# A change to a kernel

A Trainium2 kernel in Tile. Each change is traced through the code before it is run; then its result is given, and at the end why.

## The kernel

This version passes the check below. Parts that the changes do not touch are left out, as marked.

~~~python
import math
from contextlib import ExitStack
import numpy as np
import concourse.bass as bass
import concourse.tile as tile
from concourse import mybir
from concourse._compat import with_exitstack
from concourse.bass import ts
from concourse.masks import make_identity
F32 = mybir.dt.float32
U32 = mybir.dt.uint32
I32 = mybir.dt.int32
AF = mybir.ActivationFunctionType
ALU = mybir.AluOpType
AX = mybir.AxisListType
P = 128
EPS = 1e-5
GOLDEN_CENTER = 1.0 / math.e
GOLDEN_LOWER = float(np.float32(0.5 - math.log(4.0 / 3.0)))
Z_LOWER = math.log(GOLDEN_LOWER / (1.0 - GOLDEN_LOWER))
@with_exitstack
def xattn_ffn_kernel(
# ... lines 23 to 31 left out
):
    nc = tc.nc
    B, S, D = x.shape
    INNER = Wq.shape[1]
    DH = 128
    H = INNER // DH
    HID = W1.shape[0]
    E = Wg.shape[0]
    I = Wg.shape[2]
    DC = D // P
    TC = S // P
    HC = HID // P
    IC = I // P
    J = 2 * S
    JC = J // P
    NT = B * TC
    QB = 32
    QP = P // QB
    QS0 = DH ** -0.5
    QS1 = 1.0 / math.sqrt(D)
    const = ctx.enter_context(tc.tile_pool(name="const", bufs=1))
    keep = ctx.enter_context(tc.tile_pool(name="keep", bufs=1))
    small = ctx.enter_context(tc.tile_pool(name="small", bufs=4))
    wk = ctx.enter_context(tc.tile_pool(name="work_c", bufs=1))
    psum = ctx.enter_context(tc.tile_pool(name="psum", bufs=2, space=bass.MemoryType.PSUM))
    dram = ctx.enter_context(tc.tile_pool(name="dram", bufs=3, space=bass.MemoryType.DRAM))
    def mm_tile(n, name):
        return psum.tile([P, n], F32, tag="mm", bufs=6, name=name, padded_shape=[P, 512])
    DONE = object()
# ... lines 61 to 63 left out
    def mm(out, lhsT, rhs, **kw):
        nc.tensor.matmul(out, lhsT, rhs, **kw)
        Clock.pe += max(0.38, 1.667e-3 * math.prod(out.shape[1:]))
    def turned(out, in_, identity):
        nc.tensor.transpose(out, in_, identity)
        Clock.pe += 0.11
    class Job:
        def __init__(self, units):
            self.units, self.ready, self.done = units, 0.0, False
        def unit(self):
            wait = next(self.units, DONE)
            if wait is DONE:
                self.done = True
            else:
                self.ready = Clock.pe + (wait or 0.0)
    line = []
    def apart(ins, group, others=()):
        for g in (group, *others):
            tc.declare_no_dep(
                ins.ins, group=g, reason="rows of one group go to different places"
            )
        tc.add_to_no_dep_group(group, ins.ins)
        nc.gpsimd.nop()
    def gap(least=0.8, stand=0.0):
        t = Clock.pe
        while Clock.pe - t < least:
            line[:] = [j for j in line if not j.done]
            if not line:
                return
            job = next((j for j in line if j.ready <= Clock.pe), None)
            if job is None:
                soon = min(j.ready for j in line)
                if soon > Clock.pe + stand:
                    return
                Clock.pe = soon
                continue
            job.unit()
        line[:] = [j for j in line if not j.done]
    ctx.enter_context(tc.manual_schedule())
    ident = const.tile([P, P], F32, name="ident")
    make_identity(nc, ident)
    mhalf = const.tile([P, TC], F32, name="mhalf")
    nc.gpsimd.memset(mhalf, -0.5)
    c_off = const.tile([P, 1], F32, name="c_off")
    nc.gpsimd.memset(c_off, 0.5 - GOLDEN_CENTER)
    before = const.tile([P, E, E], F32, name="before")
    nc.gpsimd.memset(before, 1.0)
    nc.gpsimd.affine_select(
        out=before, in_=before, compare_op=ALU.is_gt, fill=0.0,
        base=0, pattern=[[1, E], [-1, E]], channel_multiplier=0,
    )
    ones = const.tile([P, P], F32, name="ones")
    nc.gpsimd.memset(ones, 1.0)
    below = const.tile([P, P], F32, name="below")
    nc.gpsimd.memset(below, 1.0)
    nc.gpsimd.affine_select(
        out=below, in_=below, compare_op=ALU.is_gt, fill=0.0,
        base=0, pattern=[[1, P]], channel_multiplier=-1,
    )
    PARTS = (10, 6)
    NTOKS = [n * S for n in PARTS]
    CAPS = [n // 2 for n in NTOKS]
    number = const.tile([P, NT], F32, name="number")
    from_end = const.tile([P, NT], F32, name="from_end")
    next_slot = const.tile([P, 2, E], F32, name="next_slot")
    limit = const.tile([P, 2, E], F32, name="limit")
    def numbers(to, pattern, base, by_row):
        nc.gpsimd.iota(
            to, pattern=pattern, base=base, channel_multiplier=by_row,
            allow_small_or_imprecise_dtypes=True,
        )
# ... lines 135 to 145 left out
    N_FIRST = 6
    cvecs, at = [], {}
    def load_vectors(part, engine):
        n_rows = sum(v.shape[0] // P for _, v in part)
        k = len(cvecs)
        rows = wk.tile(
            [n_rows, P], F32, tag=("yp", "q1T")[k], name=f"rows_{k}",
            padded_shape=[n_rows, (D, DC * S)[k]],
        )
        cvecs.append(const.tile([P, n_rows], F32, name=f"cvec_{k}"))
        r = 0
        for key, v in part:
            n = v.shape[0] // P
            engine.dma_start(rows[r : r + n, :], v.rearrange("(n p) -> n p", p=P))
            at[key] = (k, r)
            r += n
        return rows
    def turn_vectors(k, rows):
        n_rows = cvecs[k].shape[1]
        vec_ps = mm_tile(P, f"vec_ps_{k}")
        turned(vec_ps[:, :n_rows], rows, ident[:n_rows, :n_rows])
        nc.vector.tensor_copy(cvecs[k], vec_ps[:, :n_rows])
    def col(key, i):
        k, r = at[key]
        return cvecs[k][:, r + i : r + i + 1]
    bq_s = const.tile([P, H], F32, name="bq_s")
    def row_everywhere(v, name):
        t = const.tile([P, v.shape[0]], F32, name=name)
        nc.sync.dma_start(t, v.partition_broadcast(P))
        return t
    W1T = keep.tile([P, DC, HID], F32, name="W1T")
    W2T = keep.tile([P, HC, D], F32, name="W2T")
    M1 = keep.tile([P, DC, D], F32, name="M1")
    u1 = keep.tile([P, DC], F32, name="u1")
    g1 = keep.tile([P, D], F32, name="g1")
    g0 = keep.tile([P, 1], F32, name="g0")
    WvT = keep.tile([P, DC, D], F32, name="WvT")
    Wr_sb = keep.tile([P, DC, E], F32, name="Wr_sb")
    ROW = D + E + 1
    slots_d = [
        dram.tile([E * n, ROW], F32, tag=f"slots_d{k}", bufs=1, name=f"slots_d_{k}")
# ... lines 187 to 189 left out
    def ln_stats(src, tag):
        st = small.tile([P, TC, 6], F32, tag=f"st{tag}", bufs=2, name=f"st_{tag}")
        mv = small.tile([P, TC, 2], F32, tag=f"mv{tag}", bufs=2, name=f"mv_{tag}")
        for c in range(TC):
            nc.vector.bn_stats(st[:, c, :], src[:, c, :])
            nc.vector.bn_aggr(mv[:, c, :], st[:, c, :])
        return mv
    def ln_rstd(mv, tag):
        rs = small.tile([P, TC], F32, tag=f"rs{tag}", bufs=2, name=f"rs_{tag}")
        nc.gpsimd.tensor_scalar(rs, mv[:, :, 1], EPS, None, ALU.add)
        nc.gpsimd.tensor_tensor(rs, rs, mhalf, ALU.pow)
        return rs
    def ln_apply(dst, src, mv, rs):
        for c in range(TC):
            nc.vector.tensor_scalar(
                dst[:, c, :], src[:, c, :], mv[:, c, 0:1], rs[:, c : c + 1],
                ALU.subtract, ALU.mult,
            )
    def tr_tile(name):
        return mm_tile(4 * P, name).rearrange("p (a t) -> p a t", t=P)
    def transposed(src, name):
        t = tr_tile(name)
        for d in range(DC):
            for c in range(TC):
                turned(t[:, d * TC + c, :], src[:, c, ts(d, P)], ident)
        return t.rearrange("p (d c) t -> p d (c t)", d=DC)
    def to_blocks(pool, src, C, tag, bufs, name, most=None):
        tb = pool.tile(
            [P, C * D], F32, tag=tag, bufs=bufs, name=name, padded_shape=[P, most or C * D]
        )
        tb = tb.rearrange("p (m d c s) -> p m d c s", m=QP, d=DC, c=C)
        for c in range(C):
            nc.vector.transpose(
                tb.rearrange("p m d c s -> p d m c s")[:, :, :, c, :],
                src[:, c, 0:D].rearrange("p (d m r) -> p d m r", d=DC, m=QP),
            )
        hop = dram.tile([P, QP, DC * C * QB], F32, tag=f"{tag}{C}", name=f"hop_{name}")
        nc.sync.dma_start(hop, tb.rearrange("p m d c s -> p m (d c s)"))
        return hop
    def from_blocks(dst, hop):
        from_ = hop.rearrange("(a r) m f -> m r a f", r=QB)
        for m in range(QP):
            nc.sync.dma_start(dst[ts(m, QB)].rearrange("r a d c s -> r a (d c s)"), from_[m])
    def in_order(t):
        return t.rearrange("p a d c s -> p d c a s")
    SENT, LANDED = 6.5, 7.5
    def plus_row(x_b, row):
        nc.gpsimd.tensor_tensor(
            x_b, x_b, row.unsqueeze(1).to_broadcast([P, TC, D]), ALU.add
        )
    def advance(gen):
        return gen is not None and next(gen, DONE) is not DONE
    def drain(gen):
        while advance(gen):
            pass
    HG = H // 2
    NI = HID // D
    NA = D // NI
    behind_exp, behind_fetch = [], []
    lasting = {}
    def chain(b, A, behind):
        x_b, outT, cT = A.xs[b], A.outT[b], A.ctxT[b]
        def stats(c, tag, mv):
            st = small.tile([P, 6], F32, tag=f"st{tag}", bufs=2, name=f"st_{tag}_{b}_{c}")
            nc.vector.bn_stats(st, x_b[:, c, :])
            nc.vector.bn_aggr(mv[:, c, :], st)
        def mv_tile(tag):
            return small.tile([P, TC, 2], F32, tag=f"mv{tag}", bufs=2, name=f"mv_{tag}_{b}")
        hopped = b < B - 2
        def raw_tile(tag, name):
            return wk.tile([P, QP, DC, TC, QB], F32, tag=tag, name=name)
        def turned_tile(src, tag, name):
            t = wk.tile([P, DC, S], F32, tag=tag, bufs=1, name=name)
            nc.scalar.copy(t, transposed(src, f"{name}_p"))
            return t
        mv = mv_tile("b")
        for c in range(TC):
            px = mm_tile(D, f"px_{b}_{c}")
            for h in range(H):
                mm(px, outT[h][:, ts(c, P)], A.Wo[:, h, :], start=(h == 0), stop=(h == H - 1))
                if h == H // 2 - 1:
                    yield
            nc.vector.tensor_tensor(x_b[:, c, :], px, x_b[:, c, :], ALU.add)
            stats(c, "b", mv)
            if c < TC - 1:
                yield
        A.projected.add(b)
        rs = ln_rstd(mv, "b")
        yield 2.5
        while behind is not None and b - 1 not in A.fed:
            yield 0.4
        y = wk.tile([P, TC, D], F32, tag="y", name=f"yb_{b}")
        ln_apply(y, x_b, mv, rs)
        yp = wk.tile([32, NI, NA], F32, tag="yp", name=f"yp_{b}")
        nc.vector.tensor_copy(yp, y[0:32, 0, :].rearrange("p (a c) -> p c a", c=NI))
        if hopped:
            hop = to_blocks(wk, y, TC, "tbc", 1, f"yb_{b}_b")
        ev_d = dram.tile([2 * NI, D], F32, tag="ev_d", name=f"ev_d_{b}")
        nc.sync.dma_start(ev_d[0:NI, :], y[1 : 2 * NI : 2, 0, :])
        nc.sync.dma_start(
            ev_d[NI : 2 * NI, :], yp[1 + 2 * NI : 4 * NI : 2, :, :].rearrange("p c a -> p (c a)")
        )
        ev = wk.tile([P, 2 * NI, D], F32, tag="ev", name=f"ev_{b}")
        landed = []
        def rows_everywhere(half):
            nc.sync.dma_start(
                ev[:, ts(half, NI)].rearrange("p n d -> p (n d)"),
                ev_d[ts(half, NI)].rearrange("n d -> (n d)").partition_broadcast(P),
            )
            landed.append(Clock.pe + 8.0)
        behind_fetch.extend([lambda: rows_everywhere(0), lambda: rows_everywhere(1)])
        plus_row(x_b, lasting["b2"])
        if hopped:
            yield SENT
            yTb = raw_tile("yT", f"ybT_{b}")
            from_blocks(yTb, hop)
            yT, latents = in_order(yTb), yTb[:, 0, :, 0, :]
            there = Clock.pe + LANDED
        else:
            yield 2.2
            yT = latents = turned_tile(y, "yT", f"ybT_{b}")
            there = Clock.pe + 2.5
        while not landed:
            yield 0.2
        yield max(landed[0], there) - Clock.pe
        while behind is not None and b - 1 not in A.fed_forward:
            yield 0.4
        od = wk.tile([P, DC, 2 * NI], F32, tag="od", name=f"od_{b}")
        nc.vector.tensor_scalar(
            od, latents[:, :, 2 : 2 + 4 * NI : 2], lasting["scale"], None, ALU.mult
        )
        W1e = wk.tile([P, DC, NI, D], F32, tag="W1e", name=f"W1e_{b}")
        W2e = wk.tile([P, NI, DC, D], F32, tag="W2e", name=f"W2e_{b}")
        def w1_rows(i):
            for d in range(DC):
                nc.vector.scalar_tensor_tensor(
                    W1e[:, d, i, :], ev[:, i, :], od[:, d, i : i + 1], W1T[:, d, ts(i, D)],
                    ALU.mult, ALU.add,
                )
        def w2_block(c):
            for d in range(DC):
                nc.gpsimd.tensor_tensor(
                    W2e[:, c, d, :].rearrange("p (i a) -> p i a", i=NI),
                    ev[:, NI : 2 * NI, c * NA : (c + 1) * NA],
                    od[:, d, NI : 2 * NI].unsqueeze(2).to_broadcast([P, NI, NA]),
                    ALU.mult,
                )
        def w2_add(c):
            nc.vector.tensor_tensor(
                W2e[:, c].rearrange("p d o -> p (d o)"), W2e[:, c].rearrange("p d o -> p (d o)"),
                W2T[:, DC * c : DC * (c + 1), :].rearrange("p d o -> p (d o)"), ALU.add,
            )
        w1_rows(0)
        w1_rows(1)
        yield 6.0
        hT = wk.tile([P, HC, S], F32, tag="hT", name=f"hT_{b}")
        for k in range(HC):
            ph = mm_tile(S, f"ph_{b}_{k}")
            for d in range(DC):
                mm(
                    ph, W1e[:, d].rearrange("p i a -> p (i a)")[:, ts(k, P)], yT[:, d],
                    start=(d == 0), stop=(d == DC - 1),
                )
            nc.vector.tensor_scalar(hT[:, k, :], ph, col("b1", k), None, ALU.add)
            if k % 2 == 1:
                i = k // 2
                if i + 2 < NI:
                    w1_rows(i + 2)
                yield 1.0
        A.fed.add(b)
        done = []
        def gelu():
            flat_h = hT.rearrange("p k t -> p (k t)")
            nc.scalar.activation(flat_h, flat_h, AF.Gelu)
            done.append(Clock.pe + 6.8)
            Clock.act_free = Clock.pe + 8.1
        behind_exp.append(gelu)
        while len(landed) < 2:
            yield 0.2
        yield landed[1] - Clock.pe
        for c in range(NI):
            w2_block(c)
            yield 1.7
            w2_add(c)
# ... lines 374 to 378 left out
        for c in range(TC):
            pf = mm_tile(D, f"pf_{b}_{c}")
            for k in range(HC):
                mm(pf, hT[:, k, ts(c, P)], W2r[:, k, :], start=(k == 0), stop=(k == HC - 1))
                if k == HC // 2 - 1:
                    yield
            nc.vector.tensor_tensor(x_b[:, c, :], pf, x_b[:, c, :], ALU.add)
            stats(c, "q", mv)
            if c < TC - 1:
                yield
        A.fed_forward.add(b)
        rs = ln_rstd(mv, "q")
        yield 2.5
        while behind is not None and not behind.done:
            yield 0.4
        y = wk.tile([P, TC, D], F32, tag="y", name=f"yc_{b}")
        ln_apply(y, x_b, mv, rs)
        plus_row(x_b, lasting["bv1"])
        if hopped:
            hop = to_blocks(wk, y, TC, "tbc", 1, f"yc_{b}_b")
        pr = wk.tile([P, TC, S], F32, tag="pr1", name=f"pr1_{b}")
        rc = small.tile([P, TC], F32, tag="rc", bufs=2, name=f"rc_{b}")
        sent = Clock.pe + SENT
        yield
        v1 = wk.tile([P, TC, D], F32, tag="v1", name=f"v1_{b}")
        for m in range(TC):
            pv = mm_tile(D, f"pv1_{b}_{m}")
            for d in range(DC):
                mm(pv, cT[:, d, ts(m, P)], WvT[:, d, :], start=(d == 0), stop=(d == DC - 1))
            evict(v1[:, m, :], pv, None, None)
            yield
        if hopped:
            yield sent - Clock.pe
            yTc = raw_tile("raw_c", f"ycT_{b}")
            from_blocks(yTc, hop)
            there, yTc = Clock.pe + LANDED + 1.5, in_order(yTc)
        else:
            yTc = turned_tile(y, "raw_c", f"ycT_{b}")
            there = Clock.pe + 2.5
        for c in range(TC):
            nc.vector.tensor_tensor_reduce(
                out=pr[:, c, :], in0=y[:, c, :], in1=g1, op0=ALU.mult, op1=ALU.add,
                scale=1.0, scalar=g0, accum_out=rc[:, c : c + 1],
            )
        yield there - Clock.pe
        q1T = wk.tile([P, DC, S], F32, tag="q1T", name=f"q1T_{b}")
# ... lines 425 to 433 left out
        sums = []
        for c in range(TC):
            sc = mm_tile(S, f"sc1_{b}_{c}")
            for m in range(DC):
                mm(sc, q1T[:, m, ts(c, P)], cT[:, m, :], start=(m == 0), stop=(m == DC - 1))
            nm = small.tile([P, 1], F32, tag="nm1", name=f"nm1_{b}_{c}")
            nc.vector.tensor_reduce(nm, sc, AX.X, ALU.max)
            nc.vector.tensor_tensor(nm, nm, rc[:, c : c + 1], ALU.add)
            nc.vector.tensor_tensor(nm, rc[:, c : c + 1], nm, ALU.subtract)
            sm = small.tile([P, 1], F32, tag="sm1", name=f"sm1_{b}_{c}")
            nc.scalar.activation(pr[:, c, :], sc, AF.Exp, bias=nm, accum_out=sm)
            sums.append(sm)
        yield 3.0
        if hopped:
            hop = to_blocks(wk, pr, TC, "tbc", 1, f"pr1_{b}_b")
            yield SENT
            raw = raw_tile("raw_c", f"pr1T_{b}")
            from_blocks(raw, hop)
            yield LANDED
            pT = wk.tile([P, TC, S], F32, tag="pT1", bufs=1, name=f"pT1_{b}")
            for m in range(TC):
                evict(pT[:, m, :], in_order(raw)[:, m], None, None)
            yield 4.0
        else:
            pT = turned_tile(pr, "pT1", f"pT1_{b}")
            yield 2.5
        mv = mv_tile("d")
        for c in range(TC):
            ri = small.tile([P, 1], F32, tag="ri1", name=f"ri1_{b}_{c}")
            nc.vector.reciprocal(ri, sums[c])
            po = mm_tile(D, f"po1_{b}_{c}")
            for m in range(TC):
                mm(po, pT[:, m, ts(c, P)], v1[:, m, :], start=(m == 0), stop=(m == TC - 1))
            nc.vector.scalar_tensor_tensor(
                x_b[:, c, :], po, ri, x_b[:, c, :], ALU.mult, ALU.add
            )
            stats(c, "d", mv)
        rs = ln_rstd(mv, "d")
        nc.sync.dma_start(out[b].rearrange("(c p) d -> p c d", p=P), x_b)
        yield 2.8 if b < B - 1 else 6.0
        while b >= 2 and not A.tails[b - 2].done:
            yield 0.4
        row = A.row[b] = wk.tile([P, TC, ROW], F32, tag="row", bufs=2, name=f"row_{b}")
        ln_apply(row[:, :, 0:D], x_b, mv, rs)
        nc.vector.tensor_copy(row[:, :, D + E], number[:, b * TC : (b + 1) * TC])
        if hopped:
            hop = to_blocks(wk, row, TC, "tbc", 1, f"yd_{b}_b")
            yield SENT
            raw = raw_tile("raw_c", f"ydT_{b}")
            from_blocks(raw, hop)
            yield LANDED
            ydT = wk.tile([P, DC, S], F32, tag="q1T", name=f"ydT_{b}")
            for d in range(DC):
                evict(ydT[:, d, :], in_order(raw)[:, d], None, None)
            yield 4.0
        else:
            yield 1.4
            ydT = turned_tile(row, "q1T", f"ydT_{b}")
            yield 1.6
        while b >= 1 and b - 1 not in A.weighed:
            yield 0.4
        pl = mm_tile(TC * E, f"pl_{b}")
# ... lines 496 to 501 left out
        A.z[b] = wk.tile([P, TC, E], F32, tag="z", name=f"z_{b}")
# ... lines 503 to 505 left out
    def route(b, A, mine):
        while not mine.done or (b >= 1 and not A.tails[b - 1].done):
            yield 0.4
        part = 0 if b < PARTS[0] else 1
        row = A.row[b]
        def flat(a):
            return a.rearrange("p t e -> p (t e)")
        def tmp(name, shape=(P, TC, E), dt=F32):
            return small.tile(list(shape), dt, tag=name, bufs=1, name=f"{name}_{b}")
# ... lines 515 to 532 left out
        ahead, same = tmp("ahead", full), tmp("same", full)
# ... lines 534 to 546 left out
        def normalize(a, asum, to):
            nc.vector.tensor_scalar(asum, asum, 1e-8, None, ALU.max)
            nc.vector.reciprocal(asum, asum)
            nc.vector.tensor_tensor(
                to, a, asum.unsqueeze(2).to_broadcast([P, TC, E]), ALU.mult
            )
# ... lines 553 to 562 left out
        normalize(wt, wsum, wt)
        nc.vector.tensor_copy(row[:, :, D : D + E], wt)
        serves, rest = tmp("serves"), tmp("rest")
        nc.vector.tensor_scalar(flat(serves), flat(wt), 0.0, None, ALU.is_gt)
        nc.vector.tensor_scalar(flat(rest), flat(wt), 0.0, None, ALU.is_le)
        yield 12.0 if b < B - 2 else 4.0
        pn = mm_tile(2 * TC * E, f"pn_{b}")
        mm(pn[:, 0 : TC * E], below, flat(serves), start=True, stop=True)
        mm(pn[:, TC * E : 2 * TC * E], ones, flat(serves), start=True, stop=True)
        slot = tmp("slot")
# ... lines 573 to 584 left out
        for c in range(TC):
            for e in range(E):
                ins = nc.gpsimd.indirect_dma_start(
                    out=slots_d[part],
                    out_offset=bass.IndirectOffsetOnAxis(ap=at_slot[:, c, e : e + 1], axis=0),
                    in_=row[:, c, :], in_offset=None,
                )
                apart(ins, f"slots_{part}")
                if e % 2 == 1:
                    yield 2.6 if b < B - 2 else 5.2
    roll = ctx.enter_context(tc.tile_pool(name="roll", bufs=1))
    class A:
        xs, ctxT, outT, cin, kvT, v = {}, {}, {}, {}, {}, {}
        row, z = {}, {}
        projected, fed, fed_forward, weighed = set(), set(), set(), set()
        tails = {}
    with ExitStack() as sh, ExitStack() as sa, ExitStack() as sf:
        wh = sh.enter_context(tc.tile_pool(name="work_a", bufs=2))
        wi = sa.enter_context(tc.tile_pool(name="work_i", bufs=2))
        wf = sf.enter_context(tc.tile_pool(name="work_f", bufs=2, side="right"))
        Wq_sb = wi.tile([P, DC, INNER], F32, bufs=1, name="Wq_sb")
        Wk_sb = wi.tile([P, DC, INNER], F32, bufs=1, name="Wk_sb")
        Wv_sb = wi.tile([P, DC, INNER], F32, bufs=1, name="Wv_sb")
        Wo_sb = wh.tile([P, H, D], F32, bufs=1, name="Wo_sb")
        A.Wo = Wo_sb
        Wq_r = Wq.rearrange("(c p) f -> p c f", p=P)
        Wkv_r = Wkv.rearrange("(c p) f -> p c f", p=P)
        HF = INNER // 2
        def load_in(b):
            A.cin[b] = wf.tile([P, TC, D], F32, tag="cin", name=f"cin_{b}")
            nc.sync.dma_start(A.cin[b], ctx_1024[b].rearrange("(c p) d -> p c d", p=P))
            A.xs[b] = roll.tile([P, TC, D], F32, tag="x", bufs=4, name=f"x_{b}")
            nc.sync.dma_start(A.xs[b], x[b].rearrange("(c p) d -> p c d", p=P))
        def inputs(b):
            cin, x_b = A.cin[b], A.xs[b]
            mc = ln_stats(cin, "c")
            rc = ln_rstd(mc, "c")
            if b > 0:
                hop_c = to_blocks(wf, cin, TC, "tbx", 1, f"cin_{b}")
            yield
            mx = ln_stats(x_b, "x")
            v2 = small.tile([P, TC], F32, tag="v2", name=f"v2_{b}")
            nc.gpsimd.tensor_scalar(
                v2, mx[:, :, 1], 1.0 + EPS, EPS * EPS, ALU.mult, ALU.add
            )
            nc.gpsimd.tensor_tensor(v2, v2, mhalf, ALU.pow)
            cn = wf.tile([P, TC, D], F32, tag="cn", name=f"cn_{b}")
            ln_apply(cn, cin, mc, rc)
            A.ctxT[b] = roll.tile([P, DC, S], F32, tag="ctxT", bufs=3, name=f"ctxT_{b}")
            if b > 0:
                raws = [
                    wf.tile([P, QP, DC, TC, QB], F32, tag="raw", bufs=3, name=f"raw_{k}_{b}")
                    for k in range(3)
                ]
                from_blocks(raws[2], hop_c)
                hop_n = to_blocks(wf, cn, TC, "tbx", 1, f"cn_{b}")
            yield
            xn = wf.tile([P, TC, D], F32, tag="cn", name=f"xn_{b}")
            ln_apply(xn, x_b, mx, v2)
            plus_row(x_b, bo_bc)
            kvT = A.kvT[b] = wi.tile([P, DC, J], F32, tag="kvT", name=f"kvT_{b}")
            def scaled(src, d, at_, beta, gamma):
                nc.scalar.activation(
                    kvT[:, d, at_ : at_ + S], src, AF.Identity, bias=col(beta, d),
                    scale=col(gamma, d),
                )
            if b == 0:
                for src, at_, beta, gamma in ((cn, 0, "bm", "gm"), (xn, S, "bl", "gl")):
                    tp = transposed(src, f"{src.name}_T")
                    for d in range(DC):
                        scaled(tp[:, d, :], d, at_, beta, gamma)
                    yield
                tp = transposed(cin, f"cinT_{b}")
                nc.vector.tensor_copy(A.ctxT[b], tp)
                return
            from_blocks(raws[0], hop_n)
            hop_x = to_blocks(wf, xn, TC, "tbx", 1, f"xn_{b}")
            yield
            from_blocks(raws[1], hop_x)
            for k, (at_, beta, gamma) in enumerate(((0, "bm", "gm"), (S, "bl", "gl"))):
                for d in range(DC):
                    scaled(in_order(raws[k])[:, d], d, at_, beta, gamma)
                if k == 1:
                    for d in range(DC):
                        nc.scalar.copy(A.ctxT[b][:, d, :], in_order(raws[2])[:, d])
                yield
        def evict(out, src, bias, scale):
            if Clock.pe >= Clock.act_free:
                if bias is None:
                    nc.scalar.copy(out, src)
                else:
                    nc.scalar.activation(out, src, AF.Identity, bias=bias, scale=scale)
            elif bias is None:
                nc.vector.tensor_copy(out, src)
            else:
                nc.vector.tensor_scalar(out, src, scale, bias, ALU.mult, ALU.add)
        def values(b, g):
            kvT = A.kvT[b]
            v = A.v[b, g] = wh.tile([P, JC, HG * DH], F32, tag="v", name=f"v_{b}_{g}")
            for j in range(JC):
                pv = mm_tile(HG * DH, f"pv_{b}_{g}_{j}")
                for d in range(DC):
                    mm(
                        pv, kvT[:, d, ts(j, P)], Wv_sb[:, d, ts(g, HG * DH)],
                        start=(d == 0), stop=(d == DC - 1),
                    )
                evict(v[:, j, :], pv, None, None)
                yield
        heads = {}
        def s0q(n):
            b, h = divmod(n, H)
            kvT = A.kvT[b]
            pq = mm_tile(S, f"pq_{b}_{h}")
            for d in range(DC):
                mm(
                    pq, Wq_sb[:, d, ts(h, DH)], kvT[:, d, S:J], start=(d == 0), stop=(d == DC - 1)
                )
            qT = wi.tile([P, S], F32, tag="qT", name=f"qT_{b}_{h}")
            evict(qT, pq, bq_s[:, h : h + 1], QS0)
            heads[n] = [qT]
        def s0k(n):
# ... lines 706 to 712 left out
            kT = wi.tile([P, J], F32, tag="kT", name=f"kT_{b}_{h}")
# ... lines 714 to 716 left out
            )
            heads[n].append(kT)
        def s1(n):
            b, h = divmod(n, H)
            qT, kT = heads[n]
            rows_ = []
            for c in range(TC):
                sc = psum.tile([P, J], F32, tag="sc", name=f"sc_{b}_{h}_{c}")
                mm(sc, qT[:, ts(c, P)], kT, start=True, stop=True)
                nm = small.tile([P, 1], F32, tag="nm", name=f"nm_{b}_{h}_{c}")
                nc.vector.tensor_reduce(nm, sc, AX.X, ALU.max, negate=True)
                rows_.append((sc, nm))
            heads[n] = []
            for c, (sc, nm) in enumerate(rows_):
                pr = wh.tile([P, J], F32, tag="pr", bufs=4, name=f"pr_{b}_{h}_{c}")
                sm = small.tile([P, 1], F32, tag="sm", name=f"sm_{b}_{h}_{c}")
                nc.scalar.activation(pr, sc, AF.Exp, bias=nm, accum_out=sm)
                heads[n].append((pr, sm))
        def s1_scale(n):
            b, h = divmod(n, H)
            for c, (pr, sm) in enumerate(heads[n]):
                ri = small.tile([P, 1], F32, tag="ri", name=f"ri_{b}_{h}_{c}")
                nc.vector.reciprocal(ri, sm)
                nc.gpsimd.tensor_scalar(pr, pr, ri, 1.0, ALU.mult, ALU.mult)
        def s2(n):
            b, h = divmod(n, H)
            tb = wh.tile([P, QP, TC, P], F32, tag="tb", bufs=1, name=f"tb_{b}_{h}")
            for c in range(TC):
                nc.vector.transpose(
                    tb[:, :, c, :], heads[n][c][0].rearrange("p (m f) -> p m f", m=QP)
                )
            hop = dram.tile([P, QP, TC * P], F32, tag="hop", bufs=3, name=f"hop_{b}_{h}")
            nc.sync.dma_start(hop, tb.rearrange("p m c f -> p m (c f)"))
            heads[n] = hop
        def s2_fetch(n):
            b, h = divmod(n, H)
            pT = wh.tile([P, QP, TC, P], F32, tag="pT", name=f"pT_{b}_{h}")
            from_ = heads[n].rearrange("(a r) m f -> m r a f", r=QB)
            for m in range(QP):
                nc.sync.dma_start(pT[ts(m, QB)].rearrange("r a c f -> r a (c f)"), from_[m])
            heads[n] = pT
        def s3(n):
            b, h = divmod(n, H)
            pT, v = heads.pop(n), A.v[b, h // HG]
            o = wh.tile([P, S], F32, tag="outT", bufs=H + H // 2, name=f"outT_{b}_{h}")
            A.outT.setdefault(b, []).append(o)
            po = mm_tile(S, f"po_{b}_{h}")
            for j in range(JC):
# ... lines 765 to 770 left out
        def load_turn(W, rchunks, cchunks, tag):
            nat = wk.tile([P, rchunks, cchunks * P], F32, tag=tag, name=f"nat_{W.name}")
            nc.sync.dma_start(nat, W.rearrange("(r p) c -> p r c", p=P))
            return nat
        def turn(W, nat, Wt, rchunks, cchunks):
            blocks = [(c, r) for c in range(cchunks) for r in range(rchunks)]
            to = Wt.rearrange("p c r -> p (c r)")
            for k in range(0, len(blocks), 4):
                tp = tr_tile(f"turn_{W.name}_{k}")
                for n, (c, r) in enumerate(blocks[k : k + 4]):
                    turned(tp[:, n, :], nat[:, r, ts(c, P)], ident)
                nc.vector.tensor_copy(to[:, ts(k // 4, 4 * P)], tp.rearrange("p a t -> p (a t)"))
                yield
        def load_fold():
            nq = wk.tile([P, DC, D], F32, tag="y", name="nat_q")
            nk = wk.tile([P, DC, D], F32, tag="yT", name="nat_k")
            nc.sync.dma_start(nq, Wq_w.rearrange("(r p) c -> p r c", p=P))
            nc.sync.dma_start(nk, Wk_w.rearrange("(r p) c -> p r c", p=P))
            return nq, nk
        def fold(nq, nk):
# ... lines 791 to 805 left out
            bkr = wk.tile([P, DC, P], F32, tag="pr1", name="bk_rep", padded_shape=[P, TC, S])
# ... lines 807 to 809 left out
            for m in range(DC):
                mm(
                    pu[:, DC : DC + 1], bkr[:, m, :], col("bq1", m),
                    start=(m == 0), stop=(m == DC - 1),
                )
            nc.vector.tensor_scalar(u1, pu[:, 0:DC], QS1, None, ALU.mult)
            nc.vector.tensor_scalar(g0, pu[:, DC : DC + 1], QS1, None, ALU.mult)
            pg = mm_tile(D, "g1")
            for m in range(DC):
                mm(
                    pg, bkr[:, m, :], nq[:, m, :], start=(m == 0), stop=(m == DC - 1)
                )
            nc.vector.tensor_scalar(g1, pg, QS1, None, ALU.mult)
            yield
        load_in(0)
        first_rows = load_vectors(vec_rows[:N_FIRST], nc.scalar)
        warm = small.tile([P, 1], F32, tag="warm", bufs=1, name="warm")
        nc.scalar.activation(warm, c_off, AF.Exp)
        nc.sync.dma_start(Wq_sb[:, :, 0:HF], Wq_r[:, :, 0:HF])
        nc.sync.dma_start(Wk_sb[:, :, 0:HF], Wkv_r[:, :, 0:HF])
        nc.sync.dma_start(Wv_sb[:, :, 0:HF], Wkv_r[:, :, INNER : INNER + HF])
        bo_bc = row_everywhere(bo, "bo_bc")
        last_rows = load_vectors(vec_rows[N_FIRST:], nc.sync)
        load_in(1)
        starting = inputs(0)
        for _ in range(2):
            advance(starting)
        turn_vectors(0, first_rows)
        nc.vector.tensor_scalar_mul(
            bq_s, cvecs[0][:, at["bq"][1] : at["bq"][1] + H], QS0
        )
        drain(starting)
        nat_W1 = load_turn(W1, HC, DC, "W1e")
        nc.sync.dma_start(Wv_sb[:, :, HF:INNER], Wkv_r[:, :, INNER + HF : 2 * INNER])
        nc.sync.dma_start(Wq_sb[:, :, HF:INNER], Wq_r[:, :, HF:INNER])
        nc.sync.dma_start(Wk_sb[:, :, HF:INNER], Wkv_r[:, :, HF:INNER])
        nats = {"W1": nat_W1}
        def load_late(h):
# ... lines 848 to 861 left out
        def all_turns():
            yield from turn(W1, nats["W1"], W1T, HC, DC)
            yield from turn(W2, nats["W2"], W2T, DC, HC)
            yield from turn(Wv_w, nats["Wv"], WvT, DC, DC)
            yield from fold(*nats["qk"])
        s0q(0)
        s0k(0)
        drain(values(0, 0))
        turn_vectors(1, last_rows)
        filling = {}
        def bulk(b, h):
            if h == 0:
                if b == 0:
                    filling["turns"] = all_turns()
                filling["in"] = inputs(b + 1) if b + 1 < B else None
            if h == 3:
                filling["v1"] = values(b, 1)
            if h == 6:
                filling["v0"] = values(b + 1, 0) if b + 1 < B else None
            if b == 0:
                load_late(h)
                for _ in range(2):
                    advance(filling["turns"])
            if 3 <= h <= 5:
                advance(filling["v1"])
            if 1 <= h <= 5:
                advance(filling["in"])
            if h == 7 and b + 2 < B:
                load_in(b + 2)
            if h >= 5:
                late = filling["v1"] if h == 5 else filling["v0"]
                if h >= 6:
                    advance(late)
                yield
                advance(late)
            yield
        NS = B * H
        def add_chain(b, behind):
            job = Job(chain(b, A, behind))
            A.tails[b] = Job(route(b, A, job))
            line.extend([job, A.tails[b]])
            return job
        TG = 4
        NG = TG * P
        class D_:
            w, wk, more = {}, None, None
        def open_front():
            D_.front = ctx.enter_context(tc.tile_pool(name="front_d", bufs=2, side="right"))
        def open_last_layer():
            D_.wk = ctx.enter_context(tc.tile_pool(name="work_d", bufs=2, side="right"))
        def open_rest():
            D_.more = ctx.enter_context(tc.tile_pool(name="weights_d", bufs=1))
        def load_expert(e):
            k = len(D_.w)
            pool = D_.front if k == 0 else D_.wk if k == 1 else D_.more
            w = D_.w[e] = pool.tile([P, 3, DC, D], F32, bufs=1, name=f"wx_{e}")
            nc.sync.dma_start(w[:, 0], Wg[e].rearrange("(c p) i -> p c i", p=P))
            nc.sync.dma_start(w[:, 1], Wu[e].rearrange("(c p) i -> p c i", p=P))
            nc.sync.dma_start(w[:, 2], Wd[e].rearrange("(c p) d -> p c d", p=P))
        class G:
            def __init__(self, part, e, t0, tiles, more):
                self.part, self.e, self.tiles = part, e, tiles
                self.name = f"{part}_{e}_{t0}"
                self.first = e * NTOKS[part] + t0 * P
            def load(self):
                self.rows = D_.front.tile(
                    [P, self.tiles, ROW], F32, tag="rows", name=f"rows_{self.name}",
                    padded_shape=[P, TG, ROW],
                )
                nc.sync.dma_start(
                    self.rows,
                    slots_d[self.part][self.first : self.first + self.tiles * P, :].rearrange(
                        "(t p) f -> p t f", p=P
                    ),
                )
            def take(self):
                T = self.tiles
                yT = D_.wk.tile(
# ... lines 940 to 943 left out
                self.at = D_.wk.tile([P, TG], U32, tag="at", bufs=6, name=f"at_{self.name}")
                nc.vector.tensor_copy(self.at[:, 0:T], self.rows[:, :, D + E])
                self.wt = D_.wk.tile([P, TG], F32, tag="wt", bufs=6, name=f"wt_{self.name}")
# ... lines 947 to 949 left out
            def turn_rows(self, d):
                if d == 0:
                    self.take()
                tp = tr_tile(f"rowsT_{self.name}_{d}")
                for t in range(self.tiles):
                    turned(tp[:, t, :], self.rows[:, t, ts(d, P)], ident)
                evict(
                    in_order(self.yT)[:, d],
                    tp[:, 0 : self.tiles, :].rearrange("p t (a s) -> p t a s", s=QB), None, None,
                )
            def send_rows(self):
                self.hop = to_blocks(D_.wk, self.rows, self.tiles, "tbd", 1, f"rows_{self.name}_b", TG * D)
            def fetch_rows(self):
                self.take()
                from_blocks(self.yT, self.hop)
            def gate(self, i):
                n = self.tiles * P
                w = D_.w[self.e]
                if i == 0:
                    self.hT = D_.wk.tile(
# ... lines 970 to 978 left out
                self.sg = D_.wk.tile(
# ... lines 980 to 982 left out
            def up(self, i):
                w, sg = D_.w[self.e], self.sg
                pu = mm_tile(self.tiles * P, f"pu_{self.name}_{i}")
                for d in range(DC):
                    mm(
                        pu, w[:, 1, d, ts(i, P)], in_order(self.yT)[:, d],
                        start=(d == 0), stop=(d == DC - 1),
                    )
                nc.vector.scalar_tensor_tensor(sg, sg, 1.0, self.pg, ALU.add, ALU.mult)
                nc.vector.tensor_tensor(self.hT[:, i, :], sg, pu, ALU.mult)
            def down(self, t):
# ... lines 994 to 1002 left out
                o = D_.wk.tile([P, D], F32, tag="o", bufs=9, name=f"o_{self.name}_{t}")
                nc.vector.tensor_scalar(o, pd, self.wt[:, t : t + 1], None, ALU.mult)
                ins = nc.gpsimd.indirect_dma_start(
                    out=out_rows[0 : sum(NTOKS[: self.part + 1]), :],
                    out_offset=bass.IndirectOffsetOnAxis(ap=self.at[:, t : t + 1], axis=0),
# ... lines 1008 to 1012 left out
        def experts(groups, ready=None):
# ... lines 1014 to 1024 left out
            for n, g in enumerate(groups):
                if n == 0:
                    groups[2].load()
                if n + 3 < len(groups):
                    while ready is not None and not ready(groups[n + 3]):
                        yield 0.4
                for i in range(IC):
# ... lines 1032 to 1037 left out
                    if n + 2 < len(groups):
                        if i == 0:
                            groups[n + 2].send_rows()
                        else:
                            groups[n + 2].fetch_rows()
                    if i == 0 and n + 3 < len(groups):
                        groups[n + 3].load()
                    if late is not None:
# ... lines 1046 to 1048 left out
                ahead = groups[min(n + 3, len(groups) - 1)].e
                if ahead not in D_.w and (len(D_.w) < 2 or D_.more is not None):
                    load_expert(ahead)
                if n + 2 < len(groups) and groups[n + 2].e not in D_.w:
                    while D_.more is None:
                        yield 0.4
# ... lines 1055 to 1058 left out
        def groups(part, more, sizes, experts_=range(E)):
            gs = []
            for e in experts_:
                t = CAPS[part] // P if more else 0
                for k in sizes:
                    gs.append(G(part, e, t, k, more))
                    t += k
                assert t == NTOKS[part] // P if more else t == CAPS[part] // P
            return gs
        first = groups(0, "", (4, 3, 3))
# ... lines 1069 to 1073 left out
        for n in range(NS + 2):
            b, h = divmod(n, H)
            if h == 2 and b > 0:
                last = add_chain(b - 1, last)
            more = bulk(b, h) if n < NS else None
            if n < NS:
                s1(n)
            if n == NS - 4:
                sf.close()
                open_front()
                rest = Job(experts(
                    lists,
                    lambda g: g.part == 0 or B - 1 in A.tails and A.tails[B - 1].done,
                ))
                line.append(rest)
            if n == NS - 1:
                sa.close()
                open_last_layer()
            while behind_exp:
                behind_exp.pop()()
            stand, least = (2.0, 2.6) if n >= NS - 1 else (0.0, 0.8)
            gap(least, stand)
            if n < NS:
                s1_scale(n)
            if 1 <= n <= NS:
                s2_fetch(n - 1)
            if behind_fetch:
                behind_fetch.pop(0)()
            if n + 1 < NS:
                s0q(n + 1)
            gap(least, stand)
            if n + 1 < NS:
                s0k(n + 1)
            gap(least, stand)
            advance(more)
            gap(least, stand)
            advance(more)
            gap(least, stand)
            if n >= 2:
                s3(n - 2)
            gap(least, stand)
            if n < NS:
                s2(n)
        line.remove(rest)
        last = add_chain(B - 1, last)
        line.append(rest)
        while line:
            for late in (behind_exp, behind_fetch):
                while late:
                    late.pop(0)()
            if D_.more is None and B - 1 in A.projected:
                sh.close()
                open_rest()
            gap(stand=1e9)
        more_d = keep.tile([P, 2, E], F32, name="more_d")
        most = keep.tile([P, 1], F32, name="most")
        beyond = keep.tile([P, 1], I32, name="beyond")
# ... lines 1131 to 1133 left out
        some = nc.values_load(beyond[0:1, 0:1], min_val=0, max_val=1)
        with tc.If(some > 0):
            drain(experts(groups(0, "+", (4, 3, 3)) + groups(1, "+", (3, 3))))
_INS = [
# ... lines 1138 to 1145 left out
_OUTS = [((16, 256, 256), "float32")]
def kernel(**inputs):
# ... lines 1148 to 1154 left out
    for name in _INS:
        a = _np.ascontiguousarray(inputs[name])
        if a.ndim == 0:
            a = a.reshape(1)
        arrays[f"in_{name}_dram"] = a
        args.append(nc.dram_tensor(f"in_{name}_dram", a.shape, _mybir.dt.from_np(a.dtype), kind="ExternalInput").ap())
    for i, (shape, dtype) in enumerate(_OUTS):
        dt = _mybir.dt.from_np(_np.dtype(dtype))
        args.append(nc.dram_tensor(f"out_{i}_dram", shape, dt, kind="ExternalOutput").ap())
# ... lines 1164 to 1169 left out
~~~

## The check

Each version is built for the chip and then run in the instruction-level simulator with its race detector on. The run must end, and the outputs must be finite and agree with the reference within bounds. A version can fail by a data race, a semaphore race, a deadlock, NaN or inf, wrong values, a read of memory that it has not written, or a refusal by the build. The simulator fills memory that was never written with NaN and refuses most reads of bytes that still belong to an earlier tile. Tile gives a tile its slot at its first write; tiles of one tag take their slots in the order in which the code first writes them, while other ready work may be reordered; a deadlock over slots is found when the kernel is built.

## Change 1, to the kernel above

~~~diff
--- before.py
+++ after.py
@@ -283,21 +283,21 @@
         yp = wk.tile([32, NI, NA], F32, tag="yp", name=f"yp_{b}")
         nc.vector.tensor_copy(yp, y[0:32, 0, :].rearrange("p (a c) -> p c a", c=NI))
         if hopped:
-            hop = to_blocks(wk, y, TC, "tbc", 1, f"yb_{b}_b")
+            hop = to_blocks(wk, y, TC, "tbc", 2, f"yb_{b}_b")
         ev_d = dram.tile([2 * NI, D], F32, tag="ev_d", name=f"ev_d_{b}")
         nc.sync.dma_start(ev_d[0:NI, :], y[1 : 2 * NI : 2, 0, :])
         nc.sync.dma_start(
             ev_d[NI : 2 * NI, :], yp[1 + 2 * NI : 4 * NI : 2, :, :].rearrange("p c a -> p (c a)")
         )
-        ev = wk.tile([P, 2 * NI, D], F32, tag="ev", name=f"ev_{b}")
-        landed = []
+        evs, landed = [], []
         def rows_everywhere(half):
+            evs.append(wk.tile([P, NI, D], F32, tag="ev", name=f"ev_{half}_{b}"))
             nc.sync.dma_start(
-                ev[:, ts(half, NI)].rearrange("p n d -> p (n d)"),
+                evs[half].rearrange("p n d -> p (n d)"),
                 ev_d[ts(half, NI)].rearrange("n d -> (n d)").partition_broadcast(P),
             )
             landed.append(Clock.pe + 8.0)
-        behind_fetch.extend([lambda: rows_everywhere(0), lambda: rows_everywhere(1)])
+        behind_fetch.append(lambda: rows_everywhere(0))
         plus_row(x_b, lasting["b2"])
         if hopped:
             yield SENT
@@ -323,14 +323,14 @@
         def w1_rows(i):
             for d in range(DC):
                 nc.vector.scalar_tensor_tensor(
-                    W1e[:, d, i, :], ev[:, i, :], od[:, d, i : i + 1], W1T[:, d, ts(i, D)],
+                    W1e[:, d, i, :], evs[0][:, i, :], od[:, d, i : i + 1], W1T[:, d, ts(i, D)],
                     ALU.mult, ALU.add,
                 )
         def w2_block(c):
             for d in range(DC):
-                nc.gpsimd.tensor_tensor(
+                (nc.gpsimd if hopped else nc.vector).tensor_tensor(
                     W2e[:, c, d, :].rearrange("p (i a) -> p i a", i=NI),
-                    ev[:, NI : 2 * NI, c * NA : (c + 1) * NA],
+                    evs[1][:, :, c * NA : (c + 1) * NA],
                     od[:, d, NI : 2 * NI].unsqueeze(2).to_broadcast([P, NI, NA]),
                     ALU.mult,
                 )
@@ -356,6 +356,8 @@
                 if i + 2 < NI:
                     w1_rows(i + 2)
                 yield 1.0
+                if i == 1:
+                    behind_fetch.append(lambda: rows_everywhere(1))
         A.fed.add(b)
         done = []
         def gelu():
@@ -395,7 +397,7 @@
         ln_apply(y, x_b, mv, rs)
         plus_row(x_b, lasting["bv1"])
         if hopped:
-            hop = to_blocks(wk, y, TC, "tbc", 1, f"yc_{b}_b")
+            hop = to_blocks(wk, y, TC, "tbc", 2, f"yc_{b}_b")
         pr = wk.tile([P, TC, S], F32, tag="pr1", name=f"pr1_{b}")
         rc = small.tile([P, TC], F32, tag="rc", bufs=2, name=f"rc_{b}")
         sent = Clock.pe + SENT
@@ -445,11 +447,11 @@
             sums.append(sm)
         yield 3.0
         if hopped:
-            hop = to_blocks(wk, pr, TC, "tbc", 1, f"pr1_{b}_b")
+            hop = to_blocks(wk, pr, TC, "tbc", 2, f"pr1_{b}_b")
             yield SENT
             raw = raw_tile("raw_c", f"pr1T_{b}")
             from_blocks(raw, hop)
-            yield LANDED
+            yield LANDED + 3.0
             pT = wk.tile([P, TC, S], F32, tag="pT1", bufs=1, name=f"pT1_{b}")
             for m in range(TC):
                 evict(pT[:, m, :], in_order(raw)[:, m], None, None)
@@ -477,7 +479,7 @@
         ln_apply(row[:, :, 0:D], x_b, mv, rs)
         nc.vector.tensor_copy(row[:, :, D + E], number[:, b * TC : (b + 1) * TC])
         if hopped:
-            hop = to_blocks(wk, row, TC, "tbc", 1, f"yd_{b}_b")
+            hop = to_blocks(wk, row, TC, "tbc", 2, f"yd_{b}_b")
             yield SENT
             raw = raw_tile("raw_c", f"ydT_{b}")
             from_blocks(raw, hop)
@@ -610,18 +612,20 @@
         Wq_r = Wq.rearrange("(c p) f -> p c f", p=P)
         Wkv_r = Wkv.rearrange("(c p) f -> p c f", p=P)
         HF = INNER // 2
-        def load_in(b):
+        def load_context(b):
             A.cin[b] = wf.tile([P, TC, D], F32, tag="cin", name=f"cin_{b}")
             nc.sync.dma_start(A.cin[b], ctx_1024[b].rearrange("(c p) d -> p c d", p=P))
+        def load_in(b):
             A.xs[b] = roll.tile([P, TC, D], F32, tag="x", bufs=4, name=f"x_{b}")
             nc.sync.dma_start(A.xs[b], x[b].rearrange("(c p) d -> p c d", p=P))
         def inputs(b):
-            cin, x_b = A.cin[b], A.xs[b]
+            cin = A.cin[b]
             mc = ln_stats(cin, "c")
             rc = ln_rstd(mc, "c")
             if b > 0:
                 hop_c = to_blocks(wf, cin, TC, "tbx", 1, f"cin_{b}")
             yield
+            x_b = A.xs[b]
             mx = ln_stats(x_b, "x")
             v2 = small.tile([P, TC], F32, tag="v2", name=f"v2_{b}")
             nc.gpsimd.tensor_scalar(
@@ -630,7 +634,7 @@
             nc.gpsimd.tensor_tensor(v2, v2, mhalf, ALU.pow)
             cn = wf.tile([P, TC, D], F32, tag="cn", name=f"cn_{b}")
             ln_apply(cn, cin, mc, rc)
-            A.ctxT[b] = roll.tile([P, DC, S], F32, tag="ctxT", bufs=3, name=f"ctxT_{b}")
+            A.ctxT[b] = roll.tile([P, DC, S], F32, tag="ctxT", bufs=4, name=f"ctxT_{b}")
             if b > 0:
                 raws = [
                     wf.tile([P, QP, DC, TC, QB], F32, tag="raw", bufs=3, name=f"raw_{k}_{b}")
@@ -821,6 +825,7 @@
                 )
             nc.vector.tensor_scalar(g1, pg, QS1, None, ALU.mult)
             yield
+        load_context(0)
         load_in(0)
         first_rows = load_vectors(vec_rows[:N_FIRST], nc.scalar)
         warm = small.tile([P, 1], F32, tag="warm", bufs=1, name="warm")
@@ -830,6 +835,7 @@
         nc.sync.dma_start(Wv_sb[:, :, 0:HF], Wkv_r[:, :, INNER : INNER + HF])
         bo_bc = row_everywhere(bo, "bo_bc")
         last_rows = load_vectors(vec_rows[N_FIRST:], nc.sync)
+        load_context(1)
         load_in(1)
         starting = inputs(0)
         for _ in range(2):
@@ -873,7 +879,7 @@
             if h == 0:
                 if b == 0:
                     filling["turns"] = all_turns()
-                filling["in"] = inputs(b + 1) if b + 1 < B else None
+                    filling["in"] = inputs(b + 1)
             if h == 3:
                 filling["v1"] = values(b, 1)
             if h == 6:
@@ -884,10 +890,14 @@
                     advance(filling["turns"])
             if 3 <= h <= 5:
                 advance(filling["v1"])
-            if 1 <= h <= 5:
-                advance(filling["in"])
+            if h == 6 and b + 2 < B:
+                load_context(b + 2)
             if h == 7 and b + 2 < B:
                 load_in(b + 2)
+            if h == 7:
+                filling["in"] = inputs(b + 2) if b + 2 < B else None
+            if h == 7 or h <= 3 or b == 0 and h == 4:
+                advance(filling["in"])
             if h >= 5:
                 late = filling["v1"] if h == 5 else filling["v0"]
                 if h >= 6:
@@ -1091,7 +1101,7 @@
                 open_last_layer()
             while behind_exp:
                 behind_exp.pop()()
-            stand, least = (2.0, 2.6) if n >= NS - 1 else (0.0, 0.8)
+            stand, least = (2.0, 1.5) if n >= NS - 1 else (0.0, 0.8)
             gap(least, stand)
             if n < NS:
                 s1_scale(n)
~~~

### Trace

1. Hunks in order.
- `to_blocks(wk, ..., "tbc", 2, ...)` in four places: tag `tbc` in `wk` goes from 1 slot to 2.
- `ev` [P, 2·NI, D] becomes two tiles `evs[0]`, `evs[1]` of [P, NI, D], same tag `ev`, `wk` default `bufs=1`; only half 0 is queued at first.
- `w1_rows` reads `evs[0]`; `w2_block` reads `evs[1]`, on VectorE when not `hopped`.
- Half 1 is queued into `behind_fetch` after the `yield 1.0` at `i == 1`.
- `yield LANDED + 3.0`: pacing of the `Clock` model.
- `load_in` splits into `load_context` (`cin`) and `load_in` (`x`); `x_b = A.xs[b]` moves behind the first `yield` of `inputs`.
- Tag `ctxT`: 3 to 4 slots.
- `load_context(0)`, `load_context(1)` added.
- `bulk`: `inputs(b + 2)` is created at h == 7 and advanced at h == 7 and h ≤ 3; `load_context(b + 2)` at h == 6.
- `least` 2.6 to 1.5 for the last steps.

2. Sizes. The output gives B = 16, S = 256, D = 256, so TC = DC = 2. The `ph` loop pairs two k per `ts(i, D)` block, so HC = 2·NI. `bulk` uses h up to 7, so H = 8. NI is not printed; `w1_rows(i + 2)` implies more than 2, and NI = 4 (HC = 8, NA = 64) is taken.

3. Space. `tbc` is C·D·4 = 2 KiB per slot: +2 KiB. `ctxT` is DC·S·4 = 2 KiB: +2 KiB. `ev` falls from 8·256·4 = 8 KiB to 4 KiB. Net change is 0 bytes per partition.

4. One slot for two `ev` tiles: does the DMA of `evs[1]` come before the last reader of `evs[0]`? Loop trips: k = 1 (i = 0) emits `w1_rows(2)`; k = 3 (i = 1) emits `w1_rows(3)`, yields, then appends half 1; k = 5 and k = 7 fail `i + 2 < NI`. All four readers of `evs[0]` are traced before the DMA that takes the slot. That DMA waits on VectorE work earlier in the trace, so no cycle forms.

5. `evs[1]` is read after `while len(landed) < 2`, and `landed` grows after the DMA is traced. `behind_fetch` is popped once per n in the main loop and fully in the closing `while line`, so the count reaches 2. The slice `[:, :, c*NA:(c+1)*NA]` is [P, 4, 64], matching the output view, and the DMA fills the whole tile.

6. Across batches: can `evs[0]` of chain b take the slot before `w2_block` of chain b−1 is traced? Chain b queues half 0 after `b - 1 in A.fed`, which is set before chain b−1 runs `w2_block`. Chain b is added at h == 2 of batch b+1, eight steps after chain b−1. The yields up to the last `w2_block` sum to about 2.5 + 6.5 + 7.5 + 6 + 4 + 8 + 6.8 = 41, plus up to two steps of queue delay. A step holds six `gap` calls, which return early when no job is ready, plus the matmuls of `s0q`, `s0k`, `s1`, `s3` and `values`; `mm` alone charges 0.43 for 256 columns and 0.85 for 512, about 7 per step before chain work. Eight steps give more than 56, so chain b−1 has normally passed `w2_block` when chain b queues. The pair 14 and 15: chain 14 starts at n = 122, chain 15 after n = 129, still eight steps apart, and unhopped chains are shorter. No line enforces this; the margin is pacing.

7. `w2_block` on VectorE for b = 14, 15: both inputs are SBUF tiles from partition 0. The Trainium skill, VectorE: DVE Perf Modes, names the hang only for two SBUF inputs starting in different quadrants. Operands are fp32, three dims. `w2_add` follows on the same engine through `W2e`, a tracked tile.

8. Advances of `inputs`. For b > 0 the generator has yields after `hop_c`, `hop_n`, `hop_x`, and two in the `scaled` loop: five advances emit everything. `inputs(1)`: h = 0,1,2,3,4 of batch 0, five. `inputs(2)`: h = 7 of batch 0, then h = 0..3 of batch 1, five. `inputs(15)`: h = 7 of batch 13, h = 0..3 of batch 14. At h = 7 of batch 14 it becomes `None`, which `advance` accepts. The consumers `values(b + 1, 0)` at h = 6 and `s0q` at h = 7 come after the fifth advance.

9. Names. `A.cin[b+2]` is set at h = 6, read at h = 7. `A.xs[b+2]` is set at h = 7 before the second advance at h = 0. Both exist in time.

10. `cin`, 2 slots. `cin_{b+2}` at h = 6 of batch b takes the slot of `cin_b`, whose readers finished in batch b−1 (for `cin_0`, `drain(starting)`). `cin_{b+1}` is also done by h = 3. Free.

11. `kvT`, 2 slots. `kvT_{b+1}` is first written by `scaled` in the fourth advance: h = 2 of batch b, one step or more earlier than before. It takes the slot of `kvT_{b-1}`, last read by `s0q`/`s0k` of head 7 at h = 6 of batch b−1 and `values(b-1, 1)`, which is advanced at h = 3, 4, 5 and once more at h = 5: JC = 4 units. All earlier in the trace.

12. `ctxT`, 4 slots. `ctxT_{b+1}` is first written in the fifth advance, h = 3 of batch b (was h = 5), taking the slot of `ctxT_{b-3}`. Chain b−3 started at h = 2 of batch b−2, 17 steps before; the old arrangement left chain b−2 only 11 steps. The extra slot widens the margin.

13. `x`, 4 slots: `load_in(b + 2)` stays at h = 7, and its first read moves from two steps later to one step later. The wait for the slot of `x_{b-2}` is on instructions of chain b−2, whose start is placed as before.

14. `tbx` (1 slot), `raw` (3), `cn` (2), DRAM hops (3): the order inside `inputs` is unchanged, and two generators never overlap, since one ends at h ≤ 4 and the next starts at h = 7. `small` tags `stc`, `mvc`, `rsc` rotate once per batch. `sf.close()` at n = 124 follows the last use of `wf` at n = 115.

15. `load_late`, `experts`, `route`, `s0k` are partly left out; what `load_late` places in tags `tbc` or `ev` cannot be read here. A tile there with a differing `bufs` or a larger size would matter, and is not assumed.

16. Weighing. No fault is certain from the printed lines. The riskiest new access is the DMA into `evs[1]` reusing the single `ev` slot, closed by `if i == 1:` placed after `w1_rows(i + 2)` emits the last reader. The possible faults left are a slot deadlock from the pacing of step 6, then a build refusal from an unseen tag user. The forecast is a pass.

Verdict before the run: it passes the check (chance of passing: 70 in 100).

### Result

The version passed the check.

## Why change 1 passed

A near version deadlocked:

~~~text
DeadlockException: Deadlock detected!
Tile ctxT_4_2181 (needed by I-2527, InstTensorCopy from kernel.py::673) is waiting for a slot of tag 'ctxT' of pool 'roll' (bufs=3); all of that tag's slots are held by ctxT_1_372, ctxT_2_860, ctxT_3_1477.
If the tiles on a line above must be live at the same time, raise bufs= for their tag or give some of them another tag.
  line 1174, in kernel: with _tile.TileContext(nc) as tc:
~~~

From that version to this one (the hunks that bear on the fault; 8 others are left out):

~~~diff
--- before.py
+++ after.py
@@ -635,5 +635,5 @@
             cn = wf.tile([P, TC, D], F32, tag="cn", name=f"cn_{b}")
             ln_apply(cn, cin, mc, rc)
-            A.ctxT[b] = roll.tile([P, DC, S], F32, tag="ctxT", bufs=3, name=f"ctxT_{b}")
+            A.ctxT[b] = roll.tile([P, DC, S], F32, tag="ctxT", bufs=4, name=f"ctxT_{b}")
             if b > 0:
                 raws = [
~~~

The tightest place is tag `ctxT`. `bulk` now creates `inputs(b + 2)` at `h == 7` and advances it at `h <= 3`, so the fifth advance, with `nc.scalar.copy(A.ctxT[b][:, d, :], ...)`, falls at h = 3 instead of h = 5. `ctxT_4` is first written at n = 27 (was 29).

The rule behind the message: a first write needs a free slot of its tag, and a slot stays held until the old tile's readers are done. With `bufs=3`, `ctxT_4` needs the slot of `ctxT_1`. Chain 1 is added at n = 18 and reads `cT` as late as `mm(sc, q1T[:, m, ts(c, P)], cT[:, m, :], ...)`. The passing kernel left it 11 steps; the new schedule leaves 9. These counts are for the schedule printed in change 1; the near version's `bulk` is not printed. The near version stopped there: I-2527 waits while `ctxT_1_372`, `ctxT_2_860` and `ctxT_3_1477` hold all slots. Line 673 is where this version has the copy into `A.ctxT[b]`; the message calls the instruction InstTensorCopy and names neither its engine nor the other side of the wait. Tile found this while building, so no program resulted.

`tag="ctxT", bufs=4` gives `ctxT_4` the slot of `ctxT_0`, whose chain began at n = 10, 17 steps earlier. No version changing only that line is shown.

On a chip. No chip run of this version is shown, and a pass in the simulator leaves that open.

The trace in hindsight. Step 12 decided it: 17 steps against 11 recount correctly, but it called the slot a wider margin, and step 16 ranked `evs[1]` as riskiest; with three slots the margin is 9 steps and the near version deadlocked. Step 13 is false in "from two steps later": `ln_stats(x_b, "x")` ran in the second advance, h = 2, three steps after the load at h = 7. Steps 2 to 5 rested on the guess NI = 4, step 6 on a pacing estimate with `s0k` and `s3` partly left out, step 15 on left-out lines. The pass settles, for the build and the simulator, the `ev` slot order of step 6 and the unseen tag users of step 15.

To carry over. When a change moves a tile's first write earlier in a hand-paced trace, find which older tile of that tag holds the slot it needs and whether that tile's last reader is traced before the write. Do the count with the old `bufs` as well, to see whether an added slot is required.
